# Decoder layer with causal attention and two routed expert blocks

A Trainium2 kernel in raw Bass, and a series of changes to it. Each change is traced through the code, then its result is given.

The kernel normalises eight 128-row tiles in four blocks of two (B = 4, BH = 2), runs causal attention per block, and then two expert stages: X2 chosen by token id and X3 chosen by a top-2 gate. Each engine has its own instruction stream: SP moves tiles, Pool computes reciprocal roots and issues the indirect gathers and scatters, Vector does statistics, masks and elementwise work, Scalar does activations, and Tensor does matmuls and transposes. `expert_vector`, `expert_scalar` and `expert_tensor` walk the expert tiles through `pipeline`, which unrolls a head and a tail around an optional hardware loop. PSUM banks and two- or four-slot SBUF buffers are reused throughout, and every reuse or hand-over is ordered by counting semaphores.

## The inputs

The reference program's inputs, by name, type and shape:

~~~text
x: float32 [4, 256, 256]
itok_BxS_13_99985: int32 [4, 256]
ctx_2048: float32 [4, 256, 256]
L0_attn_qkv: float32 [256, 768]
L0_attn_o_proj: float32 [256, 256]
L0_attn_gamma: float32 [256]
L0_attn_beta: float32 [256]
L0_ffn_gate_w: float32 [12, 256]
L0_ffn_w1: float32 [12, 160, 256]
L0_ffn_w2: float32 [12, 256, 160]
L0_ffn_w3: float32 [12, 160, 256]
~~~

## The kernel

This version passes the check below. Parts that the changes do not touch are left out, as marked.

~~~python
from contextlib import ExitStack
import numpy as np
import concourse.bass as bass
from concourse import mybir
F32 = mybir.dt.float32
BF16 = mybir.dt.bfloat16
I32 = mybir.dt.int32
U32 = mybir.dt.uint32
ALU = mybir.AluOpType
ACT = mybir.ActivationFunctionType
AX = mybir.AxisListType
P = 128
EPS = 1e-5
MASKED = -1e30
ROUND = 1.5 * 2.0 ** 23
def decoder_layer(nc, x, ids, ctx_t, qkv_t, wo, gamma_beta, gate_t, w13_t, w2_lo_t, w2_hi_t, out):
    T, D = x.shape
    KD = D // P
    NT = T // P
    B = ids.shape[0]
    TB = NT // B
    S = T // B
    E2 = ctx_t.shape[2]
    VOCAB = 12500
    PER_EXPERT = VOCAB // E2
    E3 = gate_t.shape[2]
    TOPK = 2
    F3 = w13_t.shape[3] // 2
    F3R = F3 - P
    HALVES = 2
    BH = B // HALVES
    NT2H = T // P // HALVES + E2 - 1
    NT2 = HALVES * NT2H
    NT3 = TOPK * T // P + E3 - 1
    LOOP = 8
    FIRST = 6
    assert KD == 2 and TB == 2 and D == 256 and P < F3 <= 2 * P
    with ExitStack() as stack:
        def sb(name, shape, dt=F32):
            return stack.enter_context(nc.sbuf_tensor(name, shape, dt))
        def sem(name):
            return stack.enter_context(nc.semaphore(name))
        h2_dram = [nc.dram_tensor(f"h2_rows{h}", [T // HALVES, D], F32).ap() for h in range(HALVES)]
        y2_dram = nc.dram_tensor("y2_rows", [T + NT2 * P, D], F32).ap()
        h3_dram = nc.dram_tensor("h3_rows", [T, D], F32).ap()
        y3_dram = nc.dram_tensor("y3_rows", [TOPK * T + NT3 * P, D], F32).ap()
        bank = [stack.enter_context(nc.psum_tensor(f"bank{i}", [P, 512], F32)) for i in range(8)]
# ... lines 48 to 62 left out
        ctx_sb = sb("ctx_sb", [P, KD, E2, D])
        gate_sb = sb("gate_sb", [P, KD, E3])
        w13_sb = sb("w13_sb", [P, KD, E3, 2 * F3])
        w2a_sb = sb("w2a_sb", [P, E3, D])
        w2b_sb = sb("w2b_sb", [F3R, E3, D])
        x_sb = sb("x_sb", [P, NT, D])
        h1_sb = sb("h1_sb", [P, NT, D])
        xn_sb = sb("xn_sb", [P, NT, D])
        xh_sb = sb("xh_sb", [P, NT, D])
        x1_sb = sb("x1_sb", [P, NT, D])
        h2_sb = xn_sb
        x2_sb = x_sb
        h3_sb = h1_sb
        y2_sb = xh_sb
        y3_sb = sb("y3_sb", [P, TOPK, NT, D])
        out_sb = x1_sb
        NORMS = 4
        stats = sb("stats", [P, NORMS, NT, 6])
# ... lines 81 to 92 left out
        class Routing:
            def __init__(self, tag, E, C, tiles):
# ... lines 95 to 125 left out
                self.s_table = sem(f"{tag}_s_table")
                self.s_ready = sem(f"{tag}_s_ready")
        R2 = Routing("r2", HALVES * E2, NT, NT2)
        half_first = sb("half_first", [P, NT])
        half_offset = sb("half_offset", [P, HALVES * E2])
        half_counted = sb("half_counted", [P, NT2])
        half_last = sb("half_last", [P, NT2])
        ntile_offset = sb("ntile_offset", [P, HALVES * E2])
        R3 = Routing("r3", E3, TOPK * NT, NT3)
        R2.psum, R2.psum_table = bank[7], bank[7][:, 64:64 + 3 * NT2]
        R2.rows, R3.rows = T // HALVES, T
        R3.psum, R3.psum_table = bank[4], bank[5][:, 0:3 * NT3]
        ids_sb = sb("ids_sb", [NT, P], I32)
        ids_f = sb("ids_f", [NT, P])
        top_val = sb("top_val", [P, NT, 8])
        top_idx = sb("top_idx", [P, NT, 8], U32)
        gap = sb("gap", [P, NT])
        top_w = sb("top_w", [P, TOPK, NT])
# ... lines 144 to 187 left out
        s_x1 = sem("s_x1")
        s_h2_out = [sem(f"s_h2_out{b}") for b in range(B)]
        s_y2_in = [sem(f"s_y2_in{b}") for b in range(B)]
        s_x2 = sem("s_x2")
# ... lines 192 to 195 left out
        s_h3T_sb = sem("s_h3T_sb")
        s_logit = sem("s_logit")
        s_max8 = sem("s_max8")
        s_idx8 = sem("s_idx8")
        s_gap = sem("s_gap")
        s_topw = sem("s_topw")
# ... lines 202 to 207 left out
        class ExpertBlock:
            def __init__(self, tag, routing, first_w, first_n, width, second_w, src, dst):
# ... lines 210 to 221 left out
                self.s_second = sem(f"{tag}_second")
                self.s_y = sem(f"{tag}_y")
                self.s_done = [sem(f"{tag}_done{m}") for m in range(4)]
            def scattered(self, eng, tiles):
                for m in range(4):
                    eng.wait_ge(self.s_done[m], 16 * len(range(m, tiles, 4)))
        X2 = ExpertBlock("x2", R2, ctx_sb, D, D, [ctx_sb[:, k] for k in range(KD)], h2_dram, y2_dram)
        X3 = ExpertBlock("x3", R3, w13_sb, 2 * F3, F3, [w2a_sb, w2b_sb], [h3_dram], y3_dram)
        def pipeline(eng, tiles, step, turn=lambda: None):
            def at(i):
                step(i, i % 4, i // 4, i)
            turns = (tiles - 1 - FIRST) // LOOP
            if turns < 2:
                turns = 0
            for i in range(FIRST):
                at(i)
            if turns:
                with nc.Fori(0, turns, engines=(eng.engine,), hint_back_edge=True) as n:
                    turn()
                    for u in range(FIRST, FIRST + LOOP):
                        step(n * LOOP + u, u % 4, n * (LOOP // 4) + u // 4, None)
            turn()
            for i in range(FIRST + LOOP * turns, tiles + 2):
                at(i)
        block = stack.enter_context(nc.Block())
        @block.sync
        def _(sp):
            rows = x.rearrange("(c p) d -> p c d", p=P)
            for b in range(B):
                sp.dma_start(x_sb[:, b * TB:(b + 1) * TB, :], rows[:, b * TB:(b + 1) * TB, :]).then_inc(s_x[b], 16)
            sp.dma_start(ctx_sb[:, :, :, :], ctx_t).then_inc(s_ctx, 16)
            sp.dma_start(gate_sb[:, :, :], gate_t).then_inc(s_gate, 16)
            sp.dma_start(w13_sb[:, :, :, :], w13_t).then_inc(s_w13, 16)
            sp.dma_start(w2a_sb[:, :, :], w2_lo_t).then_inc(s_w2a, 16)
            sp.dma_start(w2b_sb[:, :, :], w2_hi_t).then_inc(s_w2b, 16)
            h3_rows = h3_dram.rearrange("(c p) d -> p c d", p=P)
            for b in range(B):
                sp.wait_ge(s_norm[2], TB * (b + 1))
                h2_rows = h2_dram[b // BH].rearrange("(c p) d -> p c d", p=P)
                sp.dma_start(h2_rows[:, b % BH * TB:(b % BH + 1) * TB, :], h2_sb[:, b * TB:(b + 1) * TB, :]).then_inc(s_h2_out[b], 16)
            y2_rows = y2_dram[0:T, :].rearrange("(c p) d -> p c d", p=P)
            for b in range(B):
                if b % BH == 0:
                    X2.scattered(sp, NT2H * (b // BH + 1))
                sp.dma_start(y2_sb[:, b * TB:(b + 1) * TB, :], y2_rows[:, b * TB:(b + 1) * TB, :]).then_inc(s_y2_in[b], 16)
            for b in range(B):
# ... lines 268 to 281 left out
        def _(pool):
            pool.memset(ident[:, :], 0.0).then_inc(s_fill, 1)
            pool.memset(pow_half[:, :], -0.5).then_inc(s_fill, 1)
            pool.wait_ge(s_fill, 1)
            pool.affine_select(out=ident[:, :], in_=ident[:, :], compare_op=ALU.not_equal, fill=1.0, base=0,
                               pattern=[[-1, P]], channel_multiplier=1).then_inc(s_ident, 1)
            pool.memset(causal_bf[:, :], 0.0).then_inc(s_fill, 1)
            pool.memset(before_bf[:, :], 1.0).then_inc(s_fill, 1)
            pool.memset(ones_bf[:, :], 1.0).then_inc(s_fill, 1)
            pool.wait_ge(s_ident, 1)
            pool.tensor_copy(ident_bf[:, :], ident[:, :]).then_inc(s_const, 1)
            pool.wait_ge(s_fill, 5)
            pool.affine_select(out=causal_bf[:, :], in_=causal_bf[:, :], compare_op=ALU.is_ge, fill=MASKED, base=S - P,
                               pattern=[[-1, S]], channel_multiplier=1).then_inc(s_const, 1)
            pool.affine_select(out=before_bf[:, :], in_=before_bf[:, :], compare_op=ALU.is_gt, fill=0.0, base=0,
                               pattern=[[1, P]], channel_multiplier=-1).then_inc(s_const, 1)
            pool.iota(iota_slot[:, :], pattern=[[1, P]], base=0, channel_multiplier=0,
                      allow_small_or_imprecise_dtypes=True).then_inc(s_const, 1)
            pool.iota(iota_part[:, :], pattern=[[0, 1]], base=0, channel_multiplier=1,
                      allow_small_or_imprecise_dtypes=True).then_inc(s_const, 1)
            pool.iota(iota_col[:, :], pattern=[[1, TOPK * NT]], base=0, channel_multiplier=0,
                      allow_small_or_imprecise_dtypes=True).then_inc(s_const, 1)
            pool.iota(iota_bf[:, :], pattern=[[1, P]], base=0, channel_multiplier=0,
                      allow_small_or_imprecise_dtypes=True).then_inc(s_const, 1)
            for R in (R2, R3):
                pool.iota(R.spare[:, :], pattern=[[P, R.tiles]], base=R.C * P, channel_multiplier=1,
                          allow_small_or_imprecise_dtypes=True).then_inc(s_const, 1)
            def inverse_root(n, b):
                pool.wait_ge(s_var[n], b + 1)
                pool.tensor_tensor(rstd[:, n, b * TB:(b + 1) * TB], vareps[:, n, b * TB:(b + 1) * TB], pow_half[:, :],
                                   ALU.pow).then_inc(s_rstd[n], 1)
            def residual(b):
                pool.wait_ge(s_norm[0], TB * (b + 1))
                pool.tensor_tensor(xh_sb[:, b * TB:(b + 1) * TB, :], x_sb[:, b * TB:(b + 1) * TB, :],
                                   h1_sb[:, b * TB:(b + 1) * TB, :], ALU.add).then_inc(s_xh, 1)
            def half_ready(j):
                if j % NT2H == 0:
                    for b in range(BH):
                        pool.wait_ge(s_h2_out[j // NT2H * BH + b], 16)
            def route_by_slot(blk, start, ready=None, between=lambda j: None):
                def gather(j):
                    if ready is not None:
                        ready(j)
                    if j >= 4:
                        pool.wait_ge(blk.s_rowsT, j - 3)
                    pool.indirect_dma_start(
                        out=rows_in[:, j % 4, :], out_offset=None, in_=blk.src[j * len(blk.src) // blk.tiles],
                        in_offset=bass.IndirectOffsetOnAxis(ap=blk.routing.src[:, j:j + 1].bitcast(U32), axis=0),
                    ).then_inc(blk.s_in[j % 4], 16)
                def scatter(j):
                    pool.wait_ge(blk.s_y, j + 1)
                    pool.indirect_dma_start(
                        out=blk.dst, in_=rows_out[:, j % 4, :], in_offset=None,
                        out_offset=bass.IndirectOffsetOnAxis(ap=blk.routing.dest[:, j:j + 1].bitcast(U32), axis=0),
                    ).then_inc(blk.s_done[j % 4], 16)
                if start:
                    for j in range(4):
                        gather(j)
                    return
                LAG = 3
                for j in range(blk.tiles + LAG):
                    if j + 4 < blk.tiles:
                        gather(j + 4)
                    if j >= LAG:
                        scatter(j - LAG)
                    between(j - LAG)
            inverse_root(0, 0)
            inverse_root(0, 1)
            inverse_root(1, 0)
            inverse_root(0, 2)
            inverse_root(1, 1)
            residual(0)
            inverse_root(1, 2)
            residual(1)
            residual(2)
            for b in range(B):
                if b >= 1:
                    inverse_root(2, b - 1)
                if b + 3 < B:
                    inverse_root(0, b + 3)
                    inverse_root(1, b + 3)
                    residual(b + 3)
            pool.wait_ge(R2.s_ready, 1)
            route_by_slot(X2, True, half_ready)
            inverse_root(2, B - 1)
            def first_half_roots(j):
                if NT2 - 3 <= j < NT2 - 3 + BH:
                    inverse_root(3, j - (NT2 - 3))
            route_by_slot(X2, False, half_ready, first_half_roots)
            for b in range(BH, B):
                inverse_root(3, b)
            pool.wait_ge(s_h3_out, 16 * B)
            pool.wait_ge(R3.s_ready, 1)
            route_by_slot(X3, True)
            route_by_slot(X3, False)
        @block.vector
        def _(dve):
            for R in (R2, R3):
                dve.memset(R.carry[:, :], 1.0).then_inc(R.s_init, 1)
                dve.memset(R.goes_on[:, :, :], 1.0).then_inc(R.s_init, 1)
            dve.memset(half_first[:, :], 0.0).then_inc(R2.s_init, 1)
            dve.memset(half_offset[:, :], 0.0).then_inc(R2.s_init, 1)
            dve.memset(half_counted[:, :], 0.0).then_inc(R2.s_init, 1)
            dve.memset(half_last[:, :], float(E2 - 1)).then_inc(R2.s_init, 1)
            for R in (R2, R3):
                dve.wait_ge(R.s_init, 2)
                dve.memset(R.goes_on[:, :, 0:1], 0.0).then_inc(R.s_init, 1)
            dve.wait_ge(R2.s_init, 6)
            dve.memset(R2.carry[:, E2:E2 + 1], 0.0).then_inc(R2.s_init, 1)
            dve.memset(half_first[:, NT // 2:NT], float(E2)).then_inc(R2.s_init, 1)
            dve.memset(half_offset[:, E2:E2 + 1], float(NT2H)).then_inc(R2.s_init, 1)
            dve.memset(half_counted[:, NT2H:NT2], float(E2)).then_inc(R2.s_init, 1)
            dve.memset(half_last[:, NT2H:NT2], float(2 * E2 - 1)).then_inc(R2.s_init, 1)
            def moments(n, src, b):
                ts = range(b * TB, (b + 1) * TB)
                for t in ts:
                    dve.bn_stats(stats[:, n, t, :], src[:, t, :]).then_inc(s_stat[n], 1)
                for t in ts:
                    dve.wait_ge(s_stat[n], t + 1)
                    dve.bn_aggr(meanvar[:, n, t, :], stats[:, n, t, :]).then_inc(s_mv[n], 1)
                dve.wait_ge(s_mv[n], TB * (b + 1))
                dve.tensor_scalar(vareps[:, n, b * TB:(b + 1) * TB], meanvar[:, n, b * TB:(b + 1) * TB, 1], EPS, None,
                                  ALU.add).then_inc(s_var[n], 1)
            def normalise(n, dst, src, b):
                dve.wait_ge(s_rstd[n], b + 1)
                for t in range(b * TB, (b + 1) * TB):
                    dve.tensor_scalar(dst[:, t, :], src[:, t, :], meanvar[:, n, t, 0:1], rstd[:, n, t:t + 1],
                                      ALU.subtract, ALU.mult).then_inc(s_norm[n], 1)
            def norm_a(b):
                dve.wait_ge(s_x[b], 16)
                moments(0, x_sb, b)
            def norm_b(b):
                normalise(0, h1_sb, x_sb, b)
                dve.wait_ge(s_norm[0], TB * (b + 1))
                moments(1, h1_sb, b)
            def norm_c(b):
                normalise(1, xn_sb, h1_sb, b)
            def row_max(b):
                for i in range(TB):
                    t = b * TB + i
                    dve.wait_ge(s_score, t + 1)
                    dve.tensor_reduce(negmax[:, t:t + 1], bank[3 + i][:, 0:(i + 1) * P], AX.X, ALU.max,
                                      negate=True).then_inc(s_max, 1)
            def prob_transposed(b):
                dve.wait_ge(s_probT, b + 1)
                if b >= 2:
                    dve.wait_ge(s_attn, b - 1)
                dve.tensor_copy(probT_sb[:, b % 2, :, :], bank[5][:, 0:3 * P]).then_inc(s_probT_sb, 1)
                dve.wait_ge(s_exp, TB * (b + 1))
                dve.reciprocal(rowinv[:, b * TB:(b + 1) * TB], rowsum[:, b * TB:(b + 1) * TB]).then_inc(s_inv, 1)
            def attention_out(b):
                dve.wait_ge(s_attn, b + 1)
                dve.wait_ge(s_inv, b + 1)
                dve.wait_ge(s_xh, b + 1)
                for i in range(TB):
                    t = b * TB + i
                    dve.scalar_tensor_tensor(out=x1_sb[:, t, :], in0=bank[6][:, i * D:(i + 1) * D],
                                             scalar=rowinv[:, t:t + 1], in1=xh_sb[:, t, :], op0=ALU.mult,
                                             op1=ALU.add).then_inc(s_x1, 1)
                dve.wait_ge(s_x1, TB * (b + 1))
                moments(2, x1_sb, b)
            def token_experts():
                dve.wait_ge(s_idsT, 1)
# ... lines 445 to 453 left out
                def __init__(self, R, done):
                    self.R, self.n = R, done
                def step(self, ins):
                    self.n += 1
                    ins.then_inc(self.R.s_step, 1)
                def join(self):
                    dve.wait_ge(self.R.s_step, self.n)
            def slot_onehot(R):
                E, C = R.E, R.C
                dve.tensor_tensor(R.onehot[:, :, :], iota_slot[:, 0:E].rearrange("p (e o) -> p e o", o=1).to_broadcast([P, E, C]),
                                  R.expert[:, :].rearrange("p (o c) -> p o c", o=1).to_broadcast([P, E, C]),
                                  ALU.is_equal).then_inc(R.s_onehot, 1)
            def slot_ranks(R, done):
                own = Steps(R, done)
                step, join = own.step, own.join
                E, C, NTL = R.E, R.C, R.tiles
                dve.wait_ge(R.s_counts, 1)
                in_tile = R.psum[:, 0:E * C]
                totals = R.psum[:, 256:256 + E * C]
                flat = lambda a: a[:, :, :].rearrange("p e c -> p (e c)")
                step(dve.tensor_tensor_scan(flat(R.cum), flat(R.goes_on), totals, 0.0, ALU.mult, ALU.add))
                join()
# ... lines 476 to 510 left out
            def slot_rows(R, done):
                own = Steps(R, done)
                step, join = own.step, own.join
                C, NTL = R.C, R.tiles
                join()
                step(dve.tensor_scalar(R.tile_of[:, :], R.tile_x[:, :], ROUND, -ROUND, ALU.add, ALU.add))
                join()
                step(dve.tensor_tensor(R.at_tile[:, :, 2, :],
                                       iota_slot[:, 0:NTL].rearrange("p (o j) -> p o j", o=1).to_broadcast([P, C, NTL]),
                                       R.tile_of[:, :].rearrange("p (c o) -> p c o", o=1).to_broadcast([P, C, NTL]),
                                       ALU.is_equal))
                step(dve.scalar_tensor_tensor(out=R.row_of[:, :], in0=R.tile_of[:, :], scalar=float(-P), in1=R.slot[:, :],
                                              op0=ALU.mult, op1=ALU.add))
                join()
                step(dve.tensor_scalar(R.at_tile[:, :, 0, :], R.at_tile[:, :, 2, :], iota_part[:, 0:1], None, ALU.mult))
                step(dve.tensor_tensor(R.at_tile[:, :, 1, :], R.at_tile[:, :, 2, :],
                                       iota_col[:, 0:C].rearrange("p (c o) -> p c o", o=1).to_broadcast([P, C, NTL]),
                                       ALU.mult))
                for c in range(C):
                    dve.tensor_scalar(R.at_row[:, c, :], iota_bf[:, :], R.row_of[:, c:c + 1], None,
                                      ALU.is_equal).then_inc(R.s_rows, 1)
                return own.n
            def slot_tables(R, done):
                own = Steps(R, done)
                step, join = own.step, own.join
                dve.wait_ge(R.s_table, 1)
                step(dve.tensor_copy(R.table[:, :, :], R.psum_table))
                join()
                step(dve.scalar_tensor_tensor(out=R.dest_f[:, :], in0=R.table[:, 1, :], scalar=float(P),
                                              in1=R.table[:, 0, :], op0=ALU.mult, op1=ALU.add))
                step(dve.scalar_tensor_tensor(out=R.unused[:, :], in0=R.table[:, 2, :], scalar=0.0, in1=R.spare[:, :],
                                              op0=ALU.is_equal, op1=ALU.mult))
                join()
                step(dve.tensor_tensor(R.dest[:, :], R.dest_f[:, :], R.unused[:, :], ALU.add))
                join()
                dve.tensor_scalar(R.src[:, :], R.dest[:, :], R.rows - 1, None, ALU.bitwise_and).then_inc(R.s_ready, 1)
            def expert_vector(blk, after=lambda i: None):
                factor0 = blk.first_n - blk.width
                def step(i, m, q, known):
                    def rows_transposed(j, mj):
                        dve.wait_ge(blk.s_rowsT, j + 1)
                        if known is None or known >= 1:
                            dve.wait_ge(blk.s_first, j - 1)
                        dve.tensor_copy(rowsT[:, mj % 2, :, :], bank[mj % 2][:, 0:D]).then_inc(blk.s_rowsT_sb, 1)
                    if known == 0:
                        dve.wait_ge(blk.s_rowsT, 1)
                        dve.tensor_copy(rowsT[:, 0, :, :], bank[0][:, 0:D]).then_inc(blk.s_rowsT_sb, 1)
                    if known is None or known + 1 < blk.tiles:
                        rows_transposed(i + 1, m + 1)
                    if blk is X3 and (known is None or 2 <= known):
                        dve.wait_ge(blk.s_prodT, i - 1)
                        if known is None or known >= 4:
                            dve.wait_ge(blk.s_second, i - 3)
                        dve.tensor_copy(prodT[0:F3R, m % 2, 1, :], bank[m % 2][0:F3R, D:D + P]).then_inc(blk.s_rest_sb, 1)
                    if known is None or known < blk.tiles:
                        dve.wait_ge(blk.s_silu, i + 1)
                        if known is None or known >= 2:
                            dve.wait_ge(blk.s_prodT, i - 1)
                        dve.tensor_tensor(prod_sb[:, m % 2, 0:blk.width], silu_sb[:, m % 2, 0:blk.width],
                                          bank[2 + m % 2][:, factor0:factor0 + blk.width], ALU.mult).then_inc(blk.s_prod, 1)
                    after(known)
                pipeline(dve, blk.tiles, step)
            norm_a(0)
            norm_a(1)
            norm_b(0)
            dve.wait_ge(s_ids, 16)
            dve.tensor_copy(ids_f[:, :], ids_sb[:, :]).then_inc(s_idsf, 1)
            norm_a(2)
            norm_b(1)
            norm_c(0)
            token_experts()
            dve.wait_ge(s_const, 9)
            slot_onehot(R2)
            norm_b(2)
            norm_c(1)
            n = slot_ranks(R2, E2 - 1)
            for b in range(B):
                row_max(b)
                if b >= 1:
                    attention_out(b - 1)
                if b + 2 < B:
                    norm_c(b + 2)
                prob_transposed(b)
                if b + 3 < B:
                    norm_a(b + 3)
                    n = slot_rows(R2, n)
                if b >= 1:
                    normalise(2, h2_sb, x1_sb, b - 1)
                if b == 1:
                    slot_tables(R2, n)
                if b + 3 < B:
                    norm_b(b + 3)
            attention_out(B - 1)
            normalise(2, h2_sb, x1_sb, B - 1)
            def second_residual(b):
                dve.wait_ge(s_y2_in[b], 16)
                dve.tensor_tensor(x2_sb[:, b * TB:(b + 1) * TB, :], x1_sb[:, b * TB:(b + 1) * TB, :],
                                  y2_sb[:, b * TB:(b + 1) * TB, :], ALU.add).then_inc(s_x2, 1)
                dve.wait_ge(s_x2, b + 1)
                moments(3, x2_sb, b)
            def second_norm(b):
                t = b * TB
                dve.wait_ge(s_rstd[3], b + 1)
                dve.scalar_tensor_tensor(out=shift[:, b:b + 1], in0=meanvar[:, 3, t + 1, 0:1], scalar=-1.0,
                                         in1=rstd[:, 3, t + 1:t + 2], op0=ALU.mult, op1=ALU.mult).then_inc(s_shift, 1)
                dve.tensor_scalar(h3_sb[:, t, :], x2_sb[:, t, :], meanvar[:, 3, t, 0:1], rstd[:, 3, t:t + 1],
                                  ALU.subtract, ALU.mult).then_inc(s_norm[3], 1)
            def best_two(t):
                dve.wait_ge(s_logit, t + 1)
                lg = bank[2 + t % 2][:, 0:E3]
                dve.max(top_val[:, t, :], lg).then_inc(s_max8, 1)
                dve.wait_ge(s_max8, t + 1)
                dve.max_index(top_idx[:, t, :], top_val[:, t, :], lg).then_inc(s_idx8, 1)
            def first_half(i):
                n = i - (NT2 - 2)
                if 0 <= n < BH:
                    second_residual(n)
                if BH <= n < 2 * BH:
                    second_norm(n - BH)
            expert_vector(X2, first_half)
            for t in range(NT // 2):
                best_two(t)
            for b in range(BH, B):
                second_residual(b)
            for b in range(BH, B):
                second_norm(b)
            for t in range(NT // 2, NT):
                best_two(t)
            dve.wait_ge(s_idx8, NT)
            dve.tensor_copy(R3.expert[:, :].rearrange("p (k t) -> p t k", k=TOPK), top_idx[:, :, 0:TOPK]).then_inc(R3.s_step, 1)
            dve.tensor_tensor(gap[:, :], top_val[:, :, 0], top_val[:, :, 1], ALU.subtract).then_inc(s_gap, 1)
            dve.wait_ge(R3.s_init, 3)
            dve.wait_ge(R3.s_step, 1)
            slot_onehot(R3)
            slot_tables(R3, slot_rows(R3, slot_ranks(R3, 1)))
            expert_vector(X3)
            for b in range(B):
                ts = range(b * TB, (b + 1) * TB)
                dve.wait_ge(s_y3_in[b], 16 * TOPK)
                if b == 0:
                    dve.wait_ge(s_topw, TOPK)
                for t in ts:
                    dve.scalar_tensor_tensor(out=out_sb[:, t, :], in0=y3_sb[:, 0, t, :], scalar=top_w[:, 0, t:t + 1],
                                             in1=x2_sb[:, t, :], op0=ALU.mult, op1=ALU.add).then_inc(s_mix, 1)
                for t in ts:
# ... lines 656 to 659 left out
        def _(act):
# ... lines 661 to 676 left out
            def projected_keys(b):
                act.wait_ge(s_pT, b + 1)
                if b >= 2:
                    act.wait_ge(s_score, TB * (b - 1))
                act.activation(pT_sb[:, b % 2, :, :], bank[1][:, :], ACT.Copy, scale=float(D) ** -0.5).then_inc(s_pT_sb, 1)
            def projected_values(b):
                act.wait_ge(s_vv, b + 1)
                if b >= 2:
                    act.wait_ge(s_attn, b - 1)
                act.activation(vv_sb[:, b % 2, :, :], bank[2][:, :], ACT.Copy).then_inc(s_vv_sb, 1)
# ... lines 687 to 707 left out
            def expert_scalar(blk):
                def step(i, m, q, known):
                    if known is None or known >= 2:
                        act.wait_ge(blk.s_prodT, i - 1)
                        if known is None or known >= 4:
                            act.wait_ge(blk.s_second, i - 3)
                        n = D if blk is X2 else P
                        act.activation(prodT[:, m % 2, 0:n // P, :], bank[4 + m % 2][:, 0:n], ACT.Copy).then_inc(blk.s_prodT_sb, 1)
                    if known is None or known < blk.tiles:
                        act.wait_ge(blk.s_first, i + 1)
                        if known is None or known >= 2:
                            act.wait_ge(blk.s_prod, i - 1)
                        act.activation(silu_sb[:, m % 2, 0:blk.width], bank[2 + m % 2][:, 0:blk.width], ACT.Silu).then_inc(blk.s_silu, 1)
                    if known is None or known >= 2:
                        act.wait_ge(blk.s_second, i - 1)
                        if known is None or known >= 6:
                            act.wait_ge(blk.s_done[(m + 2) % 4], (q - (1 if m < 2 else 0)) * 16)
                        act.activation(rows_out[:, (m + 2) % 4, :], bank[6 + m % 2][:, 0:D], ACT.Copy).then_inc(blk.s_y, 1)
                pipeline(act, blk.tiles, step)
            expert_scalar(X2)
            for t in range(NT):
                if t % TB == 0:
# ... lines 730 to 734 left out
                if t >= 2:
                    act.wait_ge(s_logit, t - 1)
                act.activation(h3T_sb[:, t % 2, :, :], bank[t % 2][:, 0:D], ACT.Copy).then_inc(s_h3T_sb, 1)
            act.wait_ge(s_gap, 1)
# ... lines 739 to 742 left out
        def _(pe):
            def product(dst, lhs, rhs, signal=None):
                for k, (a, c) in enumerate(zip(lhs, rhs)):
                    ins = pe.matmul(dst, a, c, start=(k == 0), stop=(k == len(lhs) - 1))
                if signal is not None:
                    ins.then_inc(signal, 1)
            def cols(a, k):
                return a[:, k * P:(k + 1) * P]
# ... lines 751 to 760 left out
            def transpose_xn(b):
                pe.wait_ge(s_norm[1], TB * (b + 1))
                if b == 0:
                    pe.wait_ge(s_ident, 1)
                else:
                    pe.wait_ge(s_xnT_sb, KD * b)
                for k in range(KD):
                    for i in range(TB):
                        ins = pe.transpose(bank[0][:, k * S + i * P:k * S + (i + 1) * P], cols(xn_sb[:, b * TB + i, :], k), ident[:, :])
                ins.then_inc(s_xnT, 1)
# ... lines 771 to 780 left out
            def project_values(b):
                xT = xnT_sb[:, b % 2]
                if b == 0:
                    pe.wait_ge(s_vo_sb, 1)
                else:
                    pe.wait_ge(s_vv_sb, b)
                for i in range(TB):
                    product(bank[2][:, i * D:(i + 1) * D], [cols(xT[:, k, :], i) for k in range(KD)],
                            [vo_sb[:, k, :] for k in range(KD)], s_vv if i == TB - 1 else None)
            def scores(b):
                xT, pT = xnT_sb[:, b % 2], pT_sb[:, b % 2]
                pe.wait_ge(s_pT_sb, b + 1)
                if b == 0:
                    pe.wait_ge(s_const, 2)
                if b >= 1:
                    pe.wait_ge(s_exp, TB * b)
                for i in range(TB):
                    n = (i + 1) * P
                    dst = bank[3 + i]
                    pe.matmul(dst[:, 0:n], ident_bf[:, :], causal_bf[:, S - n:S], start=True, stop=False)
                    for k in range(KD):
                        ins = pe.matmul(dst[:, 0:n], cols(pT[:, k, :], i), xT[:, k, 0:n], start=False,
                                        stop=(k == KD - 1))
                    ins.then_inc(s_score, 1)
# ... lines 805 to 811 left out
            def attend(b):
                pe.wait_ge(s_probT_sb, b + 1)
                pe.wait_ge(s_vv_sb, b + 1)
                if b >= 1:
                    pe.wait_ge(s_x1, TB * b)
                vv, pT = vv_sb[:, b % 2], probT_sb[:, b % 2]
                product(bank[6][:, 0:D], [pT[:, 0, :]], [vv[:, 0, :]])
                product(bank[6][:, D:2 * D], [pT[:, 1, :], pT[:, 2, :]], [vv[:, 0, :], vv[:, 1, :]], s_attn)
            def slot_counts(R):
                pe.wait_ge(R.s_onehot, 1)
                flat = R.onehot[:, :, :].rearrange("p e c -> p (e c)")
                pe.matmul(R.psum[:, 0:R.E * R.C], before_bf[:, :], flat, start=True, stop=True)
                pe.matmul(R.psum[:, 256:256 + R.E * R.C], ones_bf[:, :], flat, start=True, stop=True).then_inc(R.s_counts, 1)
            def slot_table(R):
                for c in range(R.C):
                    pe.wait_ge(R.s_rows, c + 1)
                    ins = pe.matmul(R.psum_table, R.at_row[:, c, :], R.at_tile[:, c, :, :].rearrange("p a j -> p (a j)"),
                                    start=(c == 0), stop=(c == R.C - 1))
                ins.then_inc(R.s_table, 1)
            def expert_tensor(blk):
                experts = blk.routing.tile_expert
                loaded = {}
                def load_expert(j):
                    return pe.value_load(experts[0:1, bass.ds(j, 1)], min_val=0, max_val=blk.first_w.shape[2] - 1)
# ... lines 836 to 844 left out
                def step(i, m, q, known):
                    if known is None or known < blk.tiles:
                        loaded[2] = load_expert(i)
                    if 0 not in loaded and (known is None or known >= 2):
                        loaded[0] = load_expert(i - 2)
                    if known == 0:
                        rows_transpose(0, 0, 1, 0)
                    if known is None or known >= 2:
                        pe.wait_ge(blk.s_prod, i - 1)
                        if known is None or known >= 4:
                            pe.wait_ge(blk.s_prodT_sb, i - 3)
                            if blk is X3:
                                pe.wait_ge(blk.s_rest_sb, i - 3)
                        src, dst = prod_sb[:, m % 2], bank[4 + m % 2]
                        pe.transpose(dst[:, 0:P], src[:, 0:P], ident[:, :])
                        if blk is X2:
                            rest = dst[:, P:2 * P]
                        else:
                            rest = bank[m % 2][0:blk.width - P, D:D + P]
                            if known is None or known < blk.tiles:
                                pe.wait_ge(blk.s_rowsT_sb, i + 1)
                        pe.transpose(rest, src[:, P:blk.width], ident[:, :]).then_inc(blk.s_prodT, 1)
                    if known is None or known + 1 < blk.tiles:
                        rows_transpose(i + 1, (m + 1) % 4, q + (2 if m == 3 else 1), None if known is None else known + 1)
                    if known is None or known < blk.tiles:
                        e = loaded[2]
                        pe.wait_ge(blk.s_rowsT_sb, i + 1)
                        if known is None or known >= 2:
                            pe.wait_ge(blk.s_prod, i - 1)
                        product(bank[2 + m % 2][:, 0:blk.first_n], [rowsT[:, m % 2, k, :] for k in range(KD)],
                                [blk.first_w[:, k, bass.ds(e, 1), :] for k in range(KD)], blk.s_first)
                    if known is None or known >= 2:
                        e = loaded[0]
                        pe.wait_ge(blk.s_prodT_sb, i - 1)
                        if blk is X3:
                            pe.wait_ge(blk.s_rest_sb, i - 1)
                        if known is None or known >= 4:
                            pe.wait_ge(blk.s_y, i - 3)
                        rest = blk.width - P
                        product(bank[6 + m % 2][:, 0:D], [prodT[:, m % 2, 0, :], prodT[0:rest, m % 2, 1, :]],
                                [blk.second_w[0][:, bass.ds(e, 1), :], blk.second_w[1][:, bass.ds(e, 1), :]], blk.s_second)
                    fresh = {k - 1: v for k, v in loaded.items() if k > 0}
                    loaded.clear()
                    loaded.update(fresh)
                def turn():
                    loaded.clear()
                pipeline(pe, blk.tiles, step, turn)
            transpose_xn(0)
            pe.wait_ge(s_idsf, 1)
            pe.transpose(bank[7][:, 0:NT], ids_f[:, :], ident[0:NT, 0:NT]).then_inc(s_idsT, 1)
            value_output_weights()
            project_keys(0)
            transpose_xn(1)
            project_values(0)
            pe.wait_ge(s_const, 3)
            slot_counts(R2)
            scores(0)
            for b in range(B):
                if b + 1 < B:
                    project_keys(b + 1)
                transpose_probs(b)
                if b + 2 < B:
                    transpose_xn(b + 2)
                if b + 1 < B:
                    project_values(b + 1)
                    scores(b + 1)
                attend(b)
                if b == 0:
                    slot_table(R2)
            pe.wait_ge(s_ctx, 16)
            pe.wait_ge(R2.s_ready, 1)
            expert_tensor(X2)
            def gate(t):
                if t == 0:
                    pe.wait_ge(s_gate, 16)
                pe.wait_ge(s_h3T_sb, t + 1)
                if t >= 2:
                    pe.wait_ge(s_idx8, t - 1)
                product(bank[2 + t % 2][:, 0:E3], [h3T_sb[:, t % 2, k, :] for k in range(KD)],
                        [gate_sb[:, k, :] for k in range(KD)], s_logit)
            for t in range(NT):
                pe.wait_ge(s_norm[3] if t % TB == 0 else s_norm3_act, t // TB + 1)
                if t >= 2:
                    pe.wait_ge(s_h3T_sb, t - 1)
                for k in range(KD):
                    ins = pe.transpose(bank[t % 2][:, k * P:(k + 1) * P], cols(h3_sb[:, t, :], k), ident[:, :])
                ins.then_inc(s_h3T, 1)
                if t % (NT // 2) > 0:
                    gate(t - 1)
                if (t + 1) % (NT // 2) == 0:
                    gate(t)
            slot_counts(R3)
            slot_table(R3)
            for s in (s_w13, s_w2a, s_w2b):
                pe.wait_ge(s, 16)
            pe.wait_ge(R3.s_ready, 1)
            expert_tensor(X3)
def build(nc, args):
    decoder_layer(nc, *args)
def kernel(**inputs):
    import concourse.bacc as _bacc
    from concourse import mybir as _mybir
    from concourse.bass_utils import run_bass_kernel_spmd as _run
    a = {k: np.asarray(v) for k, v in inputs.items()}
    x = a["x"]
    T, D = x.shape[0] * x.shape[1], x.shape[2]
    KD = D // P
    ctx, qkv, wo = a["ctx_2048"], a["L0_attn_qkv"], a["L0_attn_o_proj"]
    w1, w2, w3, gate = a["L0_ffn_w1"], a["L0_ffn_w2"], a["L0_ffn_w3"], a["L0_ffn_gate_w"]
    E2, E3 = ctx.shape[0], gate.shape[0]
    laid = {
        "x": x.reshape(T, D),
# ... lines 957 to 960 left out
        "gamma_beta": np.stack([a["L0_attn_gamma"], a["L0_attn_beta"]]).reshape(2, KD, P).transpose(2, 0, 1),
        "gate_t": gate.reshape(E3, KD, P).transpose(2, 1, 0),
        "w13_t": np.concatenate([w1, w3], axis=1).reshape(E3, -1, KD, P).transpose(3, 2, 0, 1),
        "w2_lo_t": w2[:, :, 0:P].transpose(2, 0, 1),
        "w2_hi_t": w2[:, :, P:].transpose(2, 0, 1),
    }
    nc = _bacc.Bacc("TRN2", target_bir_lowering=False, num_devices=1)
    arrays, args = {}, []
    for name, v in laid.items():
        v = np.ascontiguousarray(v)
        arrays[f"in_{name}"] = v
        args.append(nc.dram_tensor(f"in_{name}", v.shape, _mybir.dt.from_np(v.dtype), kind="ExternalInput").ap())
    args.append(nc.dram_tensor("out_rows", [T, D], _mybir.dt.float32, kind="ExternalOutput").ap())
# ... lines 974 to 977 left out
~~~

## The check

Each version is built for the chip and then run in the instruction-level simulator with its race detector on. The run must end, and the outputs must be finite and agree with the reference within bounds. A version can fail by a data race (a PSUM bank conflict among them), a semaphore race, a deadlock, NaN or inf, wrong values, a read of memory that it has not written, or a refusal by the build. The simulator fills memory that was never written with NaN and refuses most reads of bytes that still belong to an earlier tile.

## Change 1, to the kernel above

This one passes the check and is taken as given; some later changes start from it.

~~~diff
--- before.py
+++ after.py
@@ -344,7 +344,6 @@
                         gather(j + 4)
                     if j >= LAG:
                         scatter(j - LAG)
-                    between(j - LAG)
             inverse_root(0, 0)
             inverse_root(0, 1)
             inverse_root(1, 0)
@@ -355,20 +354,17 @@
             residual(1)
             residual(2)
             for b in range(B):
-                if b >= 1:
-                    inverse_root(2, b - 1)
                 if b + 3 < B:
                     inverse_root(0, b + 3)
+                if b == B - 1:
+                    pool.wait_ge(R2.s_ready, 1)
+                    route_by_slot(X2, True, half_ready)
+                inverse_root(2, b)
+                if b + 3 < B:
                     inverse_root(1, b + 3)
                     residual(b + 3)
-            pool.wait_ge(R2.s_ready, 1)
-            route_by_slot(X2, True, half_ready)
-            inverse_root(2, B - 1)
-            def first_half_roots(j):
-                if NT2 - 3 <= j < NT2 - 3 + BH:
-                    inverse_root(3, j - (NT2 - 3))
-            route_by_slot(X2, False, half_ready, first_half_roots)
-            for b in range(BH, B):
+            route_by_slot(X2, False, half_ready)
+            for b in range(B):
                 inverse_root(3, b)
             pool.wait_ge(s_h3_out, 16 * B)
             pool.wait_ge(R3.s_ready, 1)
~~~

## Change 2, on top of change 1

~~~diff
--- before.py
+++ after.py
@@ -236,7 +236,7 @@
             for i in range(FIRST):
                 at(i)
             if turns:
-                with nc.Fori(0, turns, engines=(eng.engine,), hint_back_edge=True) as n:
+                with eng.Fori(0, turns) as n:
                     turn()
                     for u in range(FIRST, FIRST + LOOP):
                         step(n * LOOP + u, u % 4, n * (LOOP // 4) + u // 4, None)
@@ -318,7 +318,7 @@
                 if j % NT2H == 0:
                     for b in range(BH):
                         pool.wait_ge(s_h2_out[j // NT2H * BH + b], 16)
-            def route_by_slot(blk, start, ready=None, between=lambda j: None):
+            def route_by_slot(blk, start, ready=None):
                 def gather(j):
                     if ready is not None:
                         ready(j)
@@ -540,7 +540,7 @@
                 step(dve.tensor_tensor(R.dest[:, :], R.dest_f[:, :], R.unused[:, :], ALU.add))
                 join()
                 dve.tensor_scalar(R.src[:, :], R.dest[:, :], R.rows - 1, None, ALU.bitwise_and).then_inc(R.s_ready, 1)
-            def expert_vector(blk, after=lambda i: None):
+            def expert_vector(blk):
                 factor0 = blk.first_n - blk.width
                 def step(i, m, q, known):
                     def rows_transposed(j, mj):
@@ -564,7 +564,6 @@
                             dve.wait_ge(blk.s_prodT, i - 1)
                         dve.tensor_tensor(prod_sb[:, m % 2, 0:blk.width], silu_sb[:, m % 2, 0:blk.width],
                                           bank[2 + m % 2][:, factor0:factor0 + blk.width], ALU.mult).then_inc(blk.s_prod, 1)
-                    after(known)
                 pipeline(dve, blk.tiles, step)
             norm_a(0)
             norm_a(1)
@@ -582,56 +581,47 @@
             n = slot_ranks(R2, E2 - 1)
             for b in range(B):
                 row_max(b)
-                if b >= 1:
-                    attention_out(b - 1)
                 if b + 2 < B:
                     norm_c(b + 2)
                 prob_transposed(b)
                 if b + 3 < B:
                     norm_a(b + 3)
+                if b == 0:
                     n = slot_rows(R2, n)
-                if b >= 1:
-                    normalise(2, h2_sb, x1_sb, b - 1)
-                if b == 1:
+                attention_out(b)
+                if b == 0:
                     slot_tables(R2, n)
                 if b + 3 < B:
                     norm_b(b + 3)
-            attention_out(B - 1)
-            normalise(2, h2_sb, x1_sb, B - 1)
+                normalise(2, h2_sb, x1_sb, b)
+            expert_vector(X2)
+            def best_two(t):
+                dve.wait_ge(s_logit, t + 1)
+                lg = bank[2 + t % 2][:, 0:E3]
+                dve.max(top_val[:, t, :], lg).then_inc(s_max8, 1)
+                dve.wait_ge(s_max8, t + 1)
+                dve.max_index(top_idx[:, t, :], top_val[:, t, :], lg).then_inc(s_idx8, 1)
             def second_residual(b):
                 dve.wait_ge(s_y2_in[b], 16)
                 dve.tensor_tensor(x2_sb[:, b * TB:(b + 1) * TB, :], x1_sb[:, b * TB:(b + 1) * TB, :],
                                   y2_sb[:, b * TB:(b + 1) * TB, :], ALU.add).then_inc(s_x2, 1)
                 dve.wait_ge(s_x2, b + 1)
                 moments(3, x2_sb, b)
-            def second_norm(b):
+            second_residual(0)
+            for b in range(B):
+                if b + 1 < B:
+                    second_residual(b + 1)
                 t = b * TB
                 dve.wait_ge(s_rstd[3], b + 1)
                 dve.scalar_tensor_tensor(out=shift[:, b:b + 1], in0=meanvar[:, 3, t + 1, 0:1], scalar=-1.0,
                                          in1=rstd[:, 3, t + 1:t + 2], op0=ALU.mult, op1=ALU.mult).then_inc(s_shift, 1)
                 dve.tensor_scalar(h3_sb[:, t, :], x2_sb[:, t, :], meanvar[:, 3, t, 0:1], rstd[:, 3, t:t + 1],
                                   ALU.subtract, ALU.mult).then_inc(s_norm[3], 1)
-            def best_two(t):
-                dve.wait_ge(s_logit, t + 1)
-                lg = bank[2 + t % 2][:, 0:E3]
-                dve.max(top_val[:, t, :], lg).then_inc(s_max8, 1)
-                dve.wait_ge(s_max8, t + 1)
-                dve.max_index(top_idx[:, t, :], top_val[:, t, :], lg).then_inc(s_idx8, 1)
-            def first_half(i):
-                n = i - (NT2 - 2)
-                if 0 <= n < BH:
-                    second_residual(n)
-                if BH <= n < 2 * BH:
-                    second_norm(n - BH)
-            expert_vector(X2, first_half)
-            for t in range(NT // 2):
-                best_two(t)
-            for b in range(BH, B):
-                second_residual(b)
-            for b in range(BH, B):
-                second_norm(b)
-            for t in range(NT // 2, NT):
-                best_two(t)
+                if b >= 1:
+                    best_two(TB * b - 2)
+                    best_two(TB * b - 1)
+            best_two(NT - 2)
+            best_two(NT - 1)
             dve.wait_ge(s_idx8, NT)
             dve.tensor_copy(R3.expert[:, :].rearrange("p (k t) -> p t k", k=TOPK), top_idx[:, :, 0:TOPK]).then_inc(R3.s_step, 1)
             dve.tensor_tensor(gap[:, :], top_val[:, :, 0], top_val[:, :, 1], ALU.subtract).then_inc(s_gap, 1)
@@ -907,6 +897,8 @@
                 attend(b)
                 if b == 0:
                     slot_table(R2)
+                if b + 1 < B:
+                    scores(b + 1)
             pe.wait_ge(s_ctx, 16)
             pe.wait_ge(R2.s_ready, 1)
             expert_tensor(X2)
@@ -925,10 +917,9 @@
                 for k in range(KD):
                     ins = pe.transpose(bank[t % 2][:, k * P:(k + 1) * P], cols(h3_sb[:, t, :], k), ident[:, :])
                 ins.then_inc(s_h3T, 1)
-                if t % (NT // 2) > 0:
+                if t >= 1:
                     gate(t - 1)
-                if (t + 1) % (NT // 2) == 0:
-                    gate(t)
+            gate(NT - 1)
             slot_counts(R3)
             slot_table(R3)
             for s in (s_w13, s_w2a, s_w2b):
~~~

The loop form changes, Vector runs `attention_out(b)` and `normalise(2, ...)` in iteration `b` and its second residual, norm and `best_two` after X2, and Tensor gains a `scores(b + 1)` call after `attend(b)`. Two things are to be checked: whether each `s_score` count awaited by `row_max` stands for that `b`'s scores, and whether `attention_out(b)` needs nothing Vector issues later.

Each call of `scores` raises `s_score` by 2. `scores(0)` makes it 2. In iteration 0 Tensor calls `scores(1)` after `project_values(1)`, making 4, then runs `attend(0)` and `slot_table(R2)`, and calls `scores(1)` again. The waits of that second call, `s_pT_sb` at 2 and `s_exp` at 2, were already met for the first, so it goes straight on to rewrite `bank[3]`.

Vector's `slot_tables(R2, n)` in iteration 0 waits for `s_table`, so Vector is ordered behind Tensor up to the end of `slot_table(R2)`. Its `row_max(1)` then waits for `s_score` at 3, which the first call supplied, and reads `bank[3]`. Nothing orders that read against the repeated matmuls. The PSUM page of the Trainium skill states that such an overlap in one bank and quadrant is not arbitrated. The count is also off: 6 stands before `scores(2)`, but `row_max(2)` comes an iteration later.

`attention_out(b)` needs `attend(b)`; the Vector work that it and the Tensor calls ahead of it wait for, `prob_transposed(b)`, `norm_c(b + 2)` and `s_x1` at 2b, is issued earlier. That place holds; the read of `bank[3]` is the data race.

Verdict: it fails with a data race.

Result: the version failed with a data race.

~~~text
PsumBankConflict: PSUM bank conflict (core 0): DVE READ(bank3) and the earlier PE WRITE(bank3) both use PSUM bank 3, partitions 0-31, and nothing orders them: the earlier instruction is PE instruction #68 and engine DVE is only synchronized with PE instructions through #65. Two engines may not access one 2048-byte PSUM bank within the same 32-partition quadrant at the same time, reads included and whether or not their bytes overlap (here partitions 0-127 on PE and 0-127 on DVE): the bank is one single-ported RAM per partition and the hardware does not arbitrate. On trn2 the NEFF runs to completion and NRT reports TRAINIUM_NC_ERROR_TYPE_PSUM_COLLISION (NRT_EXEC_COMPLETED_WITH_ERR, code 1004), a colliding read can return corrupted data and a colliding Activation or DVE write is mostly dropped; measured for every pairing of a PE write, an Activation read or write and a DVE read or write in one block, clean across quadrants and across banks. Order the two with a semaphore wait, or put them on different banks. (neuron-cc's scheduler fences such pairs, in a pass concourse does not run; Tile serializes the accesses to each PSUM bank.)
[cut]
~~~

## Change 3, to the kernel above

~~~diff
--- before.py
+++ after.py
@@ -593,10 +593,10 @@
                 prob_transposed(b)
                 if b + 3 < B:
                     norm_a(b + 3)
+                if b == 0:
                     n = slot_rows(R2, n)
-                if b >= 1:
-                    normalise(2, h2_sb, x1_sb, b - 1)
-                if b == 1:
+                attention_out(b)
+                if b == 0:
                     slot_tables(R2, n)
                 if b + 3 < B:
                     norm_b(b + 3)
~~~

In Vector's attention loop, `slot_rows` and `slot_tables` run at `b == 0`, and an `attention_out(b)` call takes the place of `normalise(2, h2_sb, x1_sb, b - 1)`. Two things are to be checked: whether `h2_sb` is written and `s_norm[2]` raised for every `b` that the sync engine stores, and whether the `attention_out` calls keep `s_x1`, `s_stat[2]` and `s_var[2]` in step with their waits.

The SP queue waits for `s_norm[2]` at 2, 4, 6 and 8 before its four stores of `h2_sb`. The only remaining producer is `normalise(2, h2_sb, x1_sb, B - 1)` after the loop, with two increments. The count can reach at most 2, blocks 0 to 2 are never normalised, and the wait for 4 could not be met. That fault shows only after Vector's loop.

An earlier one lies in iteration 1. Iteration 0 now runs `attention_out(0)`, which leaves `s_x1` at 2. Iteration 1 still runs `attention_out(b - 1)`, again block 0. It writes `x1_sb` tiles 0 and 1 anew, then executes `dve.wait_ge(s_x1, TB * (b + 1))` with the value 2, already reached before either new write. `bn_stats` therefore reads `x1_sb[:, 0, :]` with nothing ordering it behind the second write.

The VectorE page of the Trainium skill states that program order alone does not make a same-engine read-after-write safe. The rewritten values equal the old ones, so this stale read alone would not harm a chip, but the pair is an unordered write and read of `x1_sb`, a data race.

Verdict: it fails with a data race.

Result: the version failed with a data race.

~~~text
RaceCondition: Single-core race (core 0)
READ(x1_sb) without proper synchronization with prior op WRITE(x1_sb) which is DVE instruction #122, but this READ is only synchronized with DVE instructions through #118.
Prior Instruction I-710 : DVE TensorScalarPtr wait:S[s_xh]>=1 out=[dt.float32@x1_sb_set:[[2048, 128], [1, 256]]] in=[dt.float32@bank6_set:[[512, 128], [1, 256]], dt.float32@rowinv_set:[[8, 128], [1, 1]], dt.float32@xh_sb_set:[[2048, 128], [1, 256]]] op0=AluOpType.mult reverse0=False op1=AluOpType.add reverse1=False apply_transpose=False is_tensor_scalar_addr=False is_scalar_tensor_tensor=True is_tensor_tensor_scan=False negate_second_output=False  update:S[s_x1]++1
[cut]
~~~

## Change 4, on top of change 1

~~~diff
--- before.py
+++ after.py
@@ -236,7 +236,7 @@
             for i in range(FIRST):
                 at(i)
             if turns:
-                with nc.Fori(0, turns, engines=(eng.engine,), hint_back_edge=True) as n:
+                with eng.Fori(0, turns) as n:
                     turn()
                     for u in range(FIRST, FIRST + LOOP):
                         step(n * LOOP + u, u % 4, n * (LOOP // 4) + u // 4, None)
@@ -318,7 +318,7 @@
                 if j % NT2H == 0:
                     for b in range(BH):
                         pool.wait_ge(s_h2_out[j // NT2H * BH + b], 16)
-            def route_by_slot(blk, start, ready=None, between=lambda j: None):
+            def route_by_slot(blk, start, ready=None):
                 def gather(j):
                     if ready is not None:
                         ready(j)
@@ -540,7 +540,7 @@
                 step(dve.tensor_tensor(R.dest[:, :], R.dest_f[:, :], R.unused[:, :], ALU.add))
                 join()
                 dve.tensor_scalar(R.src[:, :], R.dest[:, :], R.rows - 1, None, ALU.bitwise_and).then_inc(R.s_ready, 1)
-            def expert_vector(blk, after=lambda i: None):
+            def expert_vector(blk):
                 factor0 = blk.first_n - blk.width
                 def step(i, m, q, known):
                     def rows_transposed(j, mj):
@@ -564,7 +564,6 @@
                             dve.wait_ge(blk.s_prodT, i - 1)
                         dve.tensor_tensor(prod_sb[:, m % 2, 0:blk.width], silu_sb[:, m % 2, 0:blk.width],
                                           bank[2 + m % 2][:, factor0:factor0 + blk.width], ALU.mult).then_inc(blk.s_prod, 1)
-                    after(known)
                 pipeline(dve, blk.tiles, step)
             norm_a(0)
             norm_a(1)
@@ -582,56 +581,47 @@
             n = slot_ranks(R2, E2 - 1)
             for b in range(B):
                 row_max(b)
-                if b >= 1:
-                    attention_out(b - 1)
                 if b + 2 < B:
                     norm_c(b + 2)
                 prob_transposed(b)
                 if b + 3 < B:
                     norm_a(b + 3)
+                if b == 0:
                     n = slot_rows(R2, n)
-                if b >= 1:
-                    normalise(2, h2_sb, x1_sb, b - 1)
-                if b == 1:
+                attention_out(b)
+                if b == 0:
                     slot_tables(R2, n)
                 if b + 3 < B:
                     norm_b(b + 3)
-            attention_out(B - 1)
-            normalise(2, h2_sb, x1_sb, B - 1)
+                normalise(2, h2_sb, x1_sb, b)
+            expert_vector(X2)
+            def best_two(t):
+                dve.wait_ge(s_logit, t + 1)
+                lg = bank[2 + t % 2][:, 0:E3]
+                dve.max(top_val[:, t, :], lg).then_inc(s_max8, 1)
+                dve.wait_ge(s_max8, t + 1)
+                dve.max_index(top_idx[:, t, :], top_val[:, t, :], lg).then_inc(s_idx8, 1)
             def second_residual(b):
                 dve.wait_ge(s_y2_in[b], 16)
                 dve.tensor_tensor(x2_sb[:, b * TB:(b + 1) * TB, :], x1_sb[:, b * TB:(b + 1) * TB, :],
                                   y2_sb[:, b * TB:(b + 1) * TB, :], ALU.add).then_inc(s_x2, 1)
                 dve.wait_ge(s_x2, b + 1)
                 moments(3, x2_sb, b)
-            def second_norm(b):
+            second_residual(0)
+            for b in range(B):
+                if b + 1 < B:
+                    second_residual(b + 1)
                 t = b * TB
                 dve.wait_ge(s_rstd[3], b + 1)
                 dve.scalar_tensor_tensor(out=shift[:, b:b + 1], in0=meanvar[:, 3, t + 1, 0:1], scalar=-1.0,
                                          in1=rstd[:, 3, t + 1:t + 2], op0=ALU.mult, op1=ALU.mult).then_inc(s_shift, 1)
                 dve.tensor_scalar(h3_sb[:, t, :], x2_sb[:, t, :], meanvar[:, 3, t, 0:1], rstd[:, 3, t:t + 1],
                                   ALU.subtract, ALU.mult).then_inc(s_norm[3], 1)
-            def best_two(t):
-                dve.wait_ge(s_logit, t + 1)
-                lg = bank[2 + t % 2][:, 0:E3]
-                dve.max(top_val[:, t, :], lg).then_inc(s_max8, 1)
-                dve.wait_ge(s_max8, t + 1)
-                dve.max_index(top_idx[:, t, :], top_val[:, t, :], lg).then_inc(s_idx8, 1)
-            def first_half(i):
-                n = i - (NT2 - 2)
-                if 0 <= n < BH:
-                    second_residual(n)
-                if BH <= n < 2 * BH:
-                    second_norm(n - BH)
-            expert_vector(X2, first_half)
-            for t in range(NT // 2):
-                best_two(t)
-            for b in range(BH, B):
-                second_residual(b)
-            for b in range(BH, B):
-                second_norm(b)
-            for t in range(NT // 2, NT):
-                best_two(t)
+                if b >= 1:
+                    best_two(TB * b - 2)
+                    best_two(TB * b - 1)
+            best_two(NT - 2)
+            best_two(NT - 1)
             dve.wait_ge(s_idx8, NT)
             dve.tensor_copy(R3.expert[:, :].rearrange("p (k t) -> p t k", k=TOPK), top_idx[:, :, 0:TOPK]).then_inc(R3.s_step, 1)
             dve.tensor_tensor(gap[:, :], top_val[:, :, 0], top_val[:, :, 1], ALU.subtract).then_inc(s_gap, 1)
@@ -903,10 +893,11 @@
                     transpose_xn(b + 2)
                 if b + 1 < B:
                     project_values(b + 1)
-                    scores(b + 1)
                 attend(b)
                 if b == 0:
                     slot_table(R2)
+                if b + 1 < B:
+                    scores(b + 1)
             pe.wait_ge(s_ctx, 16)
             pe.wait_ge(R2.s_ready, 1)
             expert_tensor(X2)
@@ -925,10 +916,9 @@
                 for k in range(KD):
                     ins = pe.transpose(bank[t % 2][:, k * P:(k + 1) * P], cols(h3_sb[:, t, :], k), ident[:, :])
                 ins.then_inc(s_h3T, 1)
-                if t % (NT // 2) > 0:
+                if t >= 1:
                     gate(t - 1)
-                if (t + 1) % (NT // 2) == 0:
-                    gate(t)
+            gate(NT - 1)
             slot_counts(R3)
             slot_table(R3)
             for s in (s_w13, s_w2a, s_w2b):
~~~

The loop form changes, Vector runs `attention_out(b)` and `normalise(2, ...)` in iteration `b` and its second residual, norm and `best_two` after X2, and Tensor's `scores(b + 1)` moves behind `attend(b)` and `slot_table(R2)`. Two things are to be checked: whether Vector and Tensor never wait on each other's later work in the attention loop, and whether `best_two` and `gate` agree on `s_logit` and `s_idx8`.

In iteration b Vector issues `row_max(b)`, `norm_c(b + 2)`, `prob_transposed(b)` and then `attention_out(b)`. Tensor's `attend(b)` needs `s_probT_sb` at b + 1 and `s_x1` at 2b, and the `transpose_xn(b + 2)` ahead of it needs `norm_c(b + 2)`; all are issued earlier on Vector. `slot_table(R2)` needs `slot_rows`, which precedes `attention_out(0)`. `scores(b + 1)` waits for `s_exp` at 2(b + 1) and on Vector feeds only `row_max(b + 1)`, one call per block. `normalise(2, ...)` needs `inverse_root(2, b)`, which Pool issues in its iteration b; the gathers ahead of it at b = 3 wait for `R2.s_ready` and the stores of blocks 0 and 1, whose Vector work is issued earlier. No circle forms.

`best_two` covers t = 0 to 7 in order: two tiles in each of iterations 1, 2 and 3, then 6 and 7. In iteration b, `best_two(2b - 1)` needs `gate(2b - 1)`, issued at Tensor's t = 2b, which waits for `s_norm[3]` at b + 1, raised just before. From b = 2 on, that gate waits for `s_idx8` at 2b - 2, from `best_two(2b - 3)` in iteration b - 1. `gate(NT - 1)` waits for 6, from `best_two(5)`. So each bank is rewritten only after `max_index` has read it, and both counts reach 8.

Verdict: it passes the check.

Result: the version passed the check.
